# Attention-value product written straight into row layout: removal of the transposed PSUM stage, its SBUF copy and its semaphores

A Trainium2 kernel in raw Bass, reviewed for correctness before it was run.

## The reference

~~~python
import numpy as np
import jax
import jax.numpy as jnp
def _softmax(x, axis=-1):
    return jax.nn.softmax(x, axis=axis)
def _gelu(x):
    return jax.nn.gelu(x, approximate=True)
def _silu(x):
    return jax.nn.silu(x)
def _sigmoid(x):
    return jax.nn.sigmoid(x)
def _layernorm(x, axis=-1, eps=1e-05):
    m = jnp.mean(x, axis=axis, keepdims=True)
    v = jnp.var(x, axis=axis, keepdims=True)
    return (x - m) / jnp.sqrt(v + eps)
def _scatter_add(tgt, idx, src, axis=0):
    return tgt.at[idx].add(src)
def _segment_sum(src, seg, n):
    return jax.ops.segment_sum(src, seg, n)
kernel_name = 'mk_xattn_ffn_d1_seqx_r8_473591'
def setup_inputs(seed: int=0):
    np.random.seed(seed)
    _w = jnp.asarray
    def _rec_inputs():
        import jax
        import jax.numpy as jnp
        _rk = jax.random.key(seed)
        x = -0.0002928 + 1 * jax.random.normal(jax.random.fold_in(_rk, 1), (32, 64, 128), jnp.float32)
        _lenS = 64 - jax.random.randint(jax.random.fold_in(_rk, 7), (32,), 0, max(1, 64 // 4) + 1, jnp.int32)
        _lenS2 = 64 - jax.random.randint(jax.random.fold_in(_rk, 8), (32,), 0, max(1, 64 // 4) + 1, jnp.int32)
        _ctx_1024P = jax.random.normal(jax.random.fold_in(_rk, 11), (32, 16, 128), jnp.float32)
        _ctx_1024c = jax.random.dirichlet(jax.random.fold_in(_rk, 511), 0.3 * jnp.ones((16,), jnp.float32), (32, 64))
        _ctx_1024t = jnp.einsum('bsk,bkd->bsd', _ctx_1024c, _ctx_1024P)
        _ctx_1024t = _ctx_1024t * jax.lax.rsqrt(jnp.mean(jnp.square(_ctx_1024t)) + 1e-12) * 0.953939
        ctx_1024 = -1.39393e-06 + 0.999914 * (_ctx_1024t + 0.3 * jax.random.normal(jax.random.fold_in(_rk, 611), (32, 64, 128), jnp.float32))
        _validS = jnp.arange(64)[None, :] < _lenS[:, None]
        _validS2 = jnp.arange(64)[None, :] < _lenS2[:, None]
        _causal = jnp.tril(jnp.ones((64, 64), dtype=bool))
        mask_Bx1x1xS2_bk0 = jnp.logical_not(jnp.broadcast_to(_validS2[:, None, None, :], (32, 1, 1, 64)))
        return (x, ctx_1024, mask_Bx1x1xS2_bk0)
    x, ctx_1024, mask_Bx1x1xS2_bk0 = _rec_inputs()
    def _L0_xattn_setup():
        import jax, jax.numpy as jnp
        import numpy as np
        N_HEAD = 16
        NEG_INF = -1000000000.0
        key = jax.random.key(seed)
        ks = jax.random.split(key, 8)
        B, S, D = (2, 256, 128)
        q = jax.random.normal(ks[0], (B, S, D), dtype=jnp.float32)
        k = jax.random.normal(ks[1], (B, S, D), dtype=jnp.float32)
        v = jax.random.normal(ks[2], (B, S, D), dtype=jnp.float32)
        mask = jax.random.randint(ks[3], (B, 1, 1, S), 0, 2).astype(bool)
        init = (1.0 / np.sqrt(D)).astype(np.float32) if isinstance(np.sqrt(D), np.ndarray) else np.float32(1.0 / np.sqrt(D))
        Wq = jax.random.normal(ks[4], (D, D), dtype=jnp.float32) * init
        Wk = jax.random.normal(ks[5], (D, D), dtype=jnp.float32) * init
        Wv = jax.random.normal(ks[6], (D, D), dtype=jnp.float32) * init
        Wo = jax.random.normal(ks[7], (D, D), dtype=jnp.float32) * init
        return {'q': q, 'k': k, 'v': v, 'mask': mask, 'Wq': Wq, 'Wk': Wk, 'Wv': Wv, 'Wo': Wo}
    _L0_xattn_all = _L0_xattn_setup()
    _L0_xattn_in = {k: v for k, v in _L0_xattn_all.items() if k in ('Wq', 'Wk', 'Wv', 'Wo')}
    del _L0_xattn_all
    def _L0_ffn_setup():
        import jax, jax.numpy as jnp
        import numpy as np
        DIM = 128
        EXPERT_DIM = 64
        N_EXPERTS = 16
        TOPK = 2
        SHARED_HIDDEN = EXPERT_DIM * TOPK
        B, T = (4, 128)
        def _moe_forward(x, router_w, router_bias, up_proj, gate_proj, down_proj, sh_gate, sh_up, sh_down):
            Bb, Tt, D = x.shape
            flat = x.reshape(Bb * Tt, D)
            N = flat.shape[0]
            logits = flat @ router_w.T
            topk_scores, topk_idx = jax.lax.top_k(logits + router_bias, TOPK)
            topk_scores = jax.nn.softmax(topk_scores, axis=-1)
            combine = jnp.zeros((N, N_EXPERTS), flat.dtype)
            combine = combine.at[jnp.arange(N)[:, None], topk_idx].add(topk_scores)
            up_all = jnp.einsum('nd,kde->nke', flat, up_proj)
            gate_all = jnp.einsum('nd,kde->nke', flat, gate_proj)
            hidden = jax.nn.silu(gate_all) * up_all
            down_all = jnp.einsum('nke,ked->nkd', hidden, down_proj)
            out = jnp.einsum('nk,nkd->nd', combine, down_all)
            sh_hidden = jax.nn.silu(flat @ sh_gate.T) * (flat @ sh_up.T)
            out = out + sh_hidden @ sh_down.T
            return out.reshape(Bb, Tt, D)
        key = jax.random.key(seed)
        ks = jax.random.split(key, 9)
        std = 0.02
        return {'x': jax.random.normal(ks[0], (B, T, DIM), jnp.float32), 'router_w': jax.random.normal(ks[1], (N_EXPERTS, DIM), jnp.float32) * std, 'router_bias': jnp.zeros((N_EXPERTS,), jnp.float32), 'up_proj': jax.random.normal(ks[2], (N_EXPERTS, DIM, EXPERT_DIM), jnp.float32) * std, 'gate_proj': jax.random.normal(ks[3], (N_EXPERTS, DIM, EXPERT_DIM), jnp.float32) * std, 'down_proj': jax.random.normal(ks[4], (N_EXPERTS, EXPERT_DIM, DIM), jnp.float32) * std, 'sh_gate': jax.random.normal(ks[5], (SHARED_HIDDEN, DIM), jnp.float32) * std, 'sh_up': jax.random.normal(ks[6], (SHARED_HIDDEN, DIM), jnp.float32) * std, 'sh_down': jax.random.normal(ks[7], (DIM, SHARED_HIDDEN), jnp.float32) * std}
    _L0_ffn_all = _L0_ffn_setup()
    _L0_ffn_in = {k: v for k, v in _L0_ffn_all.items() if k in ('router_w', 'router_bias', 'up_proj', 'gate_proj', 'down_proj', 'sh_gate', 'sh_up', 'sh_down')}
    del _L0_ffn_all
    return {'x': x, 'ctx_1024': ctx_1024, 'mask_Bx1x1xS2_bk0': mask_Bx1x1xS2_bk0, 'L0_xattn_Wq': _L0_xattn_in['Wq'], 'L0_xattn_Wk': _L0_xattn_in['Wk'], 'L0_xattn_Wv': _L0_xattn_in['Wv'], 'L0_xattn_Wo': _L0_xattn_in['Wo'], 'L0_ffn_router_w': _L0_ffn_in['router_w'], 'L0_ffn_router_bias': _L0_ffn_in['router_bias'], 'L0_ffn_up_proj': _L0_ffn_in['up_proj'], 'L0_ffn_gate_proj': _L0_ffn_in['gate_proj'], 'L0_ffn_down_proj': _L0_ffn_in['down_proj'], 'L0_ffn_sh_gate': _L0_ffn_in['sh_gate'], 'L0_ffn_sh_up': _L0_ffn_in['sh_up'], 'L0_ffn_sh_down': _L0_ffn_in['sh_down']}
def reference(x, ctx_1024, mask_Bx1x1xS2_bk0, L0_xattn_Wq, L0_xattn_Wk, L0_xattn_Wv, L0_xattn_Wo, L0_ffn_router_w, L0_ffn_router_bias, L0_ffn_up_proj, L0_ffn_gate_proj, L0_ffn_down_proj, L0_ffn_sh_gate, L0_ffn_sh_up, L0_ffn_sh_down):
    import jax
    import jax.numpy as jnp
    def _L0_xattn_ref(q, k, v, mask, Wq, Wk, Wv, Wo):
        import jax, jax.numpy as jnp
        import numpy as np
        N_HEAD = 16
        NEG_INF = -1000000000.0
        B, S, D = q.shape
        dk = D // N_HEAD
        scale = dk ** (-0.5)
        def split_heads(x, W):
            return (x @ W.T).reshape(B, -1, N_HEAD, dk).transpose(0, 2, 1, 3)
        qh = split_heads(q, Wq)
        kh = split_heads(k, Wk)
        vh = split_heads(v, Wv)
        scores = jnp.einsum('bhqd,bhkd->bhqk', qh, kh) / scale
        scores = jnp.where(mask, NEG_INF, scores)
        attn = jax.nn.softmax(scores, axis=-1)
        ctx = jnp.einsum('bhqk,bhkd->bhqd', attn, vh)
        ctx = ctx.transpose(0, 2, 1, 3).reshape(B, S, D)
        return ctx @ Wo.T
    def _L0_ffn_ref(x, router_w, router_bias, up_proj, gate_proj, down_proj, sh_gate, sh_up, sh_down):
        import jax, jax.numpy as jnp
        import numpy as np
        DIM = 128
        EXPERT_DIM = 64
        N_EXPERTS = 16
        TOPK = 2
        SHARED_HIDDEN = EXPERT_DIM * TOPK
        B, T = (4, 128)
        def _moe_forward(x, router_w, router_bias, up_proj, gate_proj, down_proj, sh_gate, sh_up, sh_down):
            Bb, Tt, D = x.shape
            flat = x.reshape(Bb * Tt, D)
            N = flat.shape[0]
            logits = flat @ router_w.T
            topk_scores, topk_idx = jax.lax.top_k(logits + router_bias, TOPK)
            topk_scores = jax.nn.softmax(topk_scores, axis=-1)
            combine = jnp.zeros((N, N_EXPERTS), flat.dtype)
            combine = combine.at[jnp.arange(N)[:, None], topk_idx].add(topk_scores)
            up_all = jnp.einsum('nd,kde->nke', flat, up_proj)
            gate_all = jnp.einsum('nd,kde->nke', flat, gate_proj)
            hidden = jax.nn.silu(gate_all) * up_all
            down_all = jnp.einsum('nke,ked->nkd', hidden, down_proj)
            out = jnp.einsum('nk,nkd->nd', combine, down_all)
            sh_hidden = jax.nn.silu(flat @ sh_gate.T) * (flat @ sh_up.T)
            out = out + sh_hidden @ sh_down.T
            return out.reshape(Bb, Tt, D)
        return _moe_forward(x, router_w, router_bias, up_proj, gate_proj, down_proj, sh_gate, sh_up, sh_down)
    x = x + _L0_xattn_ref(_layernorm(x, axis=-1), ctx_1024, ctx_1024, mask_Bx1x1xS2_bk0, L0_xattn_Wq, L0_xattn_Wk, L0_xattn_Wv, L0_xattn_Wo)
    x = x + _L0_ffn_ref(_layernorm(x, axis=-1), L0_ffn_router_w, L0_ffn_router_bias, L0_ffn_up_proj, L0_ffn_gate_proj, L0_ffn_down_proj, L0_ffn_sh_gate, L0_ffn_sh_up, L0_ffn_sh_down)
    return x
_drawn_inputs = setup_inputs
def setup_inputs(seed=0):
    import zlib
    import numpy as np
    out = dict(_drawn_inputs(seed))
    spreads = {'L0_ffn_router_bias': (0.0, 0.8)}
    factors = {'L0_ffn_router_w': 8.0,
     'L0_ffn_up_proj': 8.0,
     'L0_ffn_gate_proj': 8.0,
     'L0_ffn_down_proj': 8.0,
     'L0_ffn_sh_gate': 8.0,
     'L0_ffn_sh_up': 8.0,
     'L0_ffn_sh_down': 8.0}
    for name, (base, spread) in spreads.items():
        noise = np.random.default_rng([zlib.crc32(name.encode()), seed]).standard_normal(out[name].shape)
        drawn = base * np.exp(spread * noise) if base else spread * noise
        out[name] = jnp.asarray(drawn.astype(out[name].dtype))
    for name, factor in factors.items():
        out[name] = (out[name] * factor).astype(out[name].dtype)
    return out
~~~

## The kernel before

This version passed the check below.

Parts that the change does not touch are left out, as marked.

~~~python
from contextlib import ExitStack
import numpy as np
import concourse.bass as bass
from concourse import mybir
F32 = mybir.dt.float32
F32R = mybir.dt.float32r
BF16 = mybir.dt.bfloat16
U8 = mybir.dt.uint8
U32 = mybir.dt.uint32
ALU = mybir.AluOpType
ACT = mybir.ActivationFunctionType
AX_X = mybir.AxisListType.X
P = 128
BATCHES, S, D = 32, 64, 128
HEADS, DK = 16, 8
TOKENS = BATCHES * S
TILES = TOKENS // P
BPT = P // S
HG = HEADS // 2
ROWS = HG * DK
PAIRS = HEADS // 2
DV = DK + 1
PW = 32
EXPERTS, E_DIM = 16, 64
EPAIRS = EXPERTS // 2
UNITS = EPAIRS + 1
GT = 4
GROUPS = TILES // GT
GN = GT * P
LN_EPS = 1e-5
W_MOE = 3 * UNITS * P
W_UNIT = 3 * P
W_STEP = W_MOE // TILES
W_FIRST = 4 * W_STEP
CB_BUFS = 4
SCORE_SCALE = float(DK) ** 0.5
def build_program(nc, x, x_t, ctx_t, mask_row, mask_half, mask_col, w_att, router_bias, w_moe, consts, out):
    stack = ExitStack()
    with stack:
        def sb(name, shape, dt=F32):
            return stack.enter_context(nc.sbuf_tensor(name, shape, dt))
        def sem(name):
            return stack.enter_context(nc.semaphore(name))
        consts_sb = sb("consts_sb", [P, P + HG + 2 + EXPERTS])
        ident_sb = consts_sb[:, 0:P]
        hmask_sb = consts_sb[:, P:P + HG]
        half_mask_sb = consts_sb[:, P + HG:P + HG + 2]
# ... lines 48 to 57 left out
        k_all = sb("k_all", [P, TILES, 2, S])
        v_all = sb("v_all", [P, TILES, BPT, PAIRS, 2, DV])
        xt2_hi = sb("xt2_hi", [P, TOKENS], F32R)
        xt2_lo = sb("xt2_lo", [P, TOKENS], F32R)
        comb_row = [sb(f"comb_row{h}", [P, P]) for h in range(2)]
        cb = [sb(f"cb{k}", [P, GN]) for k in range(CB_BUFS)]
        comb_dram = nc.dram_tensor("comb_rows", (2, EXPERTS, TOKENS // 2), F32, kind="Internal").ap()
# ... lines 65 to 81 left out
        neg_mean_sb = sb("neg_mean_sb", [P, P])
        wqc_sb = sb("wqc_sb", [P, D])
        stats1 = [sb(f"stats1_{p}", [P, GT, 6]) for p in range(2)]
        mv1 = [sb(f"mv1_{p}", [P, GT, 2]) for p in range(2)]
        rstd1 = [sb(f"rstd1_{p}", [P, GT]) for p in range(2)]
        veps1 = [sb(f"veps1_{p}", [P, GT]) for p in range(2)]
        exp_scale = sb("exp_scale", [P, TILES])
        neg_half = sb("neg_half", [P, GT])
        eps_sb = sb("eps_sb", [P, GT])
        pause = sb("pause", [P, 8])
        q_blk = [sb(f"q_blk{p}", [P, 2, BPT, S]) for p in range(2)]
        k_blk = [sb(f"k_blk{p}", [P, 2, HG, S]) for p in range(2)]
        v_blk = [sb(f"v_blk{p}", [P, BPT, PAIRS, PW]) for p in range(2)]
        pvt_sb = sb("pvt_sb", [P, 2 * P])
        smax = [sb(f"smax{p}", [P, HEADS]) for p in range(2)]
        prob = [sb(f"prob{p}", [P, HEADS * S]) for p in range(2)]
        prob_t = [sb(f"prob_t{p}", [P, PAIRS, P]) for p in range(2)]
        inv_den = [sb(f"inv_den{p}", [P, HEADS]) for p in range(2)]
        att = [sb(f"att{p}", [P, HEADS, DK]) for p in range(2)]
        att_t = [sb(f"att_t{p}", [P, P]) for p in range(2)]
        stats2 = [sb(f"stats2_{p}", [P, 6]) for p in range(2)]
        mv2 = [sb(f"mv2_{p}", [P, 2]) for p in range(2)]
        veps2 = [sb(f"veps2_{p}", [P, 1]) for p in range(2)]
        neg_mean2 = [sb(f"neg_mean2_{p}", [P, 1]) for p in range(2)]
        bias2 = [sb(f"bias2_{p}", [P, 1]) for p in range(2)]
        rstd2 = [sb(f"rstd2_{p}", [P, 1]) for p in range(2)]
# ... lines 108 to 124 left out
        banks = [stack.enter_context(nc.psum_tensor(f"bank{i}", [P, GN], F32)) for i in range(8)]
# ... lines 126 to 147 left out
        s_kmean = sem("s_kmean")
        s_k_raw = sem("s_k_raw")
        s_ctxv0 = sem("s_ctxv0")
        s_zero = [sem(f"s_zero{h}") for h in range(2)]
# ... lines 152 to 159 left out
        s_v = sem("s_v")
        s_v_sb = sem("s_v_sb")
        s_q = sem("s_q")
        s_q_sb = sem("s_q_sb")
        s_k = sem("s_k")
        s_k_sb = sem("s_k_sb")
        s_blk = sem("s_blk")
        s_vblk = sem("s_vblk")
        s_score = [sem(f"s_score{g}") for g in range(2)]
        s_max = [sem(f"s_max{g}") for g in range(2)]
        s_sub = [sem(f"s_sub{g}") for g in range(2)]
        s_exp = [sem(f"s_exp{g}") for g in range(2)]
        s_pt = [sem(f"s_pt{h}") for h in range(2)]
        s_pt_sb = [sem(f"s_pt_sb{h}") for h in range(2)]
        s_pvt = sem("s_pvt")
        s_pvt_sb = sem("s_pvt_sb")
        s_pv = sem("s_pv")
        s_vwide = sem("s_vwide")
        s_iden = sem("s_iden")
        s_att = sem("s_att")
        s_at = sem("s_at")
        s_at_sb = sem("s_at_sb")
        s_wo = sem("s_wo")
        s_x1 = sem("s_x1")
        s_stat2 = sem("s_stat2")
        s_mv2 = sem("s_mv2")
        s_veps2 = sem("s_veps2")
        s_rstd2 = sem("s_rstd2")
        s_nmean2 = sem("s_nmean2")
        s_bias2 = sem("s_bias2")
# ... lines 190 to 216 left out
        s_moe_sb = sem("s_moe_sb")
        s_yt = sem("s_yt")
        s_y = sem("s_y")
        s_out = sem("s_out")
        x_view = x.rearrange("(t p) d -> p t d", p=P)
        out_view = out.rearrange("(t p) d -> p t d", p=P)
        wqc_ps = banks[0][:, 0:D]
        v_ps, q_ps = banks[2:4]
        k_ps = [banks[1], banks[4]]
        count_ps = banks[7]
        score_ps = banks[5:7]
        pt_ps = [banks[7], banks[0]]
        pvt_ps = banks[1][:, 0:2 * P]
        pv_ps = banks[1][:, 2 * P:]
        at_ps, wo_ps, tail_ps = (bank[:, 0:P] for bank in banks[2:5])
        gate_ps = [banks[5], banks[7]]
        up_ps = [banks[6], banks[0]]
        ct_ps = banks[2][:, 2 * P:3 * P]
        moe_ps = banks[3]
        yt_ps = banks[4]
        yt_half = [banks[4], banks[1]]
        LEAD, TRAIL = -1, 3
        STEPS = 4
        def peel(step, t):
            step(t, t % 2, lambda lag: 0 <= t - lag < TILES)
        def pipeline(eng, step):
# ... lines 243 to 247 left out
            with eng.Fori(0, bodies) as i:
                for k in range(STEPS):
                    step(i * STEPS + (start + k), (start + k) % 2, lambda lag: True)
            for t in range(end, TILES):
                peel(step, t)
# ... lines 253 to 278 left out
        def combined(eng, ops, half, written):
# ... lines 280 to 282 left out
            for k, dst in ((0, comb[half]), (1, comb_b[half])):
                last = ops.tensor_tensor(dst[:, :, :], dst[:, :, :],
                                         w_top[:, tiles, k].rearrange("p (o t) -> p o t", o=1)
                                         .broadcast_to([P, EXPERTS, TILES // 2]), ALU.mult)
            last.then_inc(written, 1)
            eng.wait_ge(written, 1)
            ops.tensor_tensor(comb[half][:, :, :], comb[half][:, :, :], comb_b[half][:, :, :], ALU.add).then_inc(written, 1)
# ... lines 290 to 294 left out
        def _(sp):
# ... lines 296 to 328 left out
                    weights_of_pair(g, pair)
                    if pair == EPAIRS - 2 and g > 0:
                        result_out(g - 1)
            for h in range(2):
                result_out(GROUPS - 1 + h)
            sp.wait_ge(s_out, 16 * (GROUPS + 1))
        @block.gpsimd
        def _(pool):
            nc.gpsimd.memset(half_sb[:, :], 0.5).then_inc(s_half, 1)
            nc.gpsimd.memset(neg_half[:, :], -0.5).then_inc(s_half, 1)
            nc.gpsimd.memset(eps_sb[:, :], LN_EPS).then_inc(s_half, 1)
            nc.gpsimd.memset(neg_mean_sb[:, :], -1.0 / D).then_inc(s_half, 1)
            for p in range(2):
                nc.gpsimd.memset(v_blk[p][:, :, :, :].rearrange("p b j w -> p (b j w)"), 0.0).then_inc(s_vwide, 1)
            nc.gpsimd.memset(v_all[:, TILES // 2:, :, :, :, :].rearrange("p t b j e d -> p (t b j e d)"), 0.0)\
                .then_inc(s_zero[1], 1)
            pool.wait_ge(s_half, 4)
            def rstd1_of(g):
                p = g % 2
                tiles = slice(g * GT, (g + 1) * GT)
                pool.wait_ge(s_veps1, g + 1)
                nc.gpsimd.tensor_tensor(rstd1[p][:, :], veps1[p][:, :], neg_half[:, :], ALU.pow).then_inc(s_rstd1, 1)
                pool.wait_ge(s_rstd1, g + 1)
                pool.wait_ge(s_any, 2)
                nc.gpsimd.tensor_tensor(exp_scale[:, tiles], rstd1[p][:, :], any_scale[:, tiles],
                                        ALU.mult).then_inc(s_escale, 1)
            def mask_ctx(g):
                cols = slice(g * GN, (g + 1) * GN)
                pool.wait_ge(s_ctxt[g], 16)
                pool.wait_ge(s_share_row, g + 1)
                nc.gpsimd.tensor_tensor(ctxt_sb[:, cols], ctxt_sb[:, cols], share_row[:, cols],
                                        ALU.mult).then_inc(s_ctxv, 1)
            def q_block(t, p, first):
                if not first:
                    pool.wait_ge(s_score[1], t - 1)
                nc.gpsimd.tensor_tensor(
                    q_blk[p][:, :, :, :],
                    q_all[:, bass.ds(t, 1), :, :].rearrange("p o g (c s) -> p (o g) c s", c=1).broadcast_to([P, 2, BPT, S]),
                    half_mask_sb.rearrange("p (o b e) -> p o b e", o=1, e=1).broadcast_to([P, 2, BPT, S]), ALU.mult)
            def k_blocks(t, p):
                for g in range(2):
                    last = nc.gpsimd.tensor_tensor(
                        k_blk[p][:, g, :, :],
                        k_all[:, bass.ds(t, 1), g, :].broadcast_to([P, HG, S]),
                        hmask_sb.rearrange("p (h o) -> p h o", o=1).broadcast_to([P, HG, S]), ALU.mult)
                last.then_inc(s_blk, 1)
            mask_ctx(1)
            pool.wait_ge(s_const, 16)
            pool.wait_ge(s_q_sb, 1)
            pool.wait_ge(s_k_sb, 1)
            q_block(0, 0, first=True)
            k_blocks(0, 0)
            mask_ctx(2)
            rstd1_of(0)
            mask_ctx(3)
            q_block(1, 1, first=True)
            k_blocks(1, 1)
            LOW_WEIGHTS = ((0, 1, 2), (3, 4), (5, 6), (7, 8))
            def low_weights(u):
                cols = slice(u * W_UNIT, (u + 1) * W_UNIT)
                pool.wait_ge(s_w_hi, min(TILES, -(-(u + 1) * W_UNIT // W_STEP)))
                nc.gpsimd.tensor_tensor(w_lo[:, cols], w_moe_sb[:, cols], w_hi[:, cols].bitcast(F32),
                                        ALU.subtract).then_inc(s_w_lo, 1)
            def step(t, p, on):
                if isinstance(t, int) and t <= TRAIL:
                    pool.wait_ge(s_q_sb, (t + 2) // GT + 1)
                    pool.wait_ge(s_k_sb, (t + 2) // GT + 1)
                if on(-2):
                    q_block(t + 2, p, first=False)
                if on(2):
                    pool.wait_ge(s_mv2, t - 1)
                    nc.gpsimd.tensor_tensor(veps2[p][:, :], mv2[p][:, 1:2], eps_sb[:, 0:1], ALU.add).then_inc(s_veps2, 1)
                    pool.wait_ge(s_veps2, t - 1)
                    nc.gpsimd.tensor_tensor(rstd2[p][:, :], veps2[p][:, :], neg_half[:, 0:1],
                                            ALU.pow).then_inc(s_rstd2, 1)
                    pool.wait_ge(s_rstd2, t - 1)
                    pool.wait_ge(s_nmean2, t - 1)
                    nc.gpsimd.tensor_tensor(bias2[p][:, :], neg_mean2[p][:, :], rstd2[p][:, :], ALU.mult).then_inc(s_bias2, 1)
                if on(-2):
                    k_blocks(t + 2, p)
                    if isinstance(t, int) and t < GROUPS - 1:
                        rstd1_of(t + 1)
                    if isinstance(t, int) and t == TRAIL:
                        pool.wait_ge(s_q_sb, GROUPS)
                        pool.wait_ge(s_k_sb, GROUPS)
                elif t - (TILES - 2) < len(LOW_WEIGHTS):
# ... lines 415 to 422 left out
            for t in range(TILES, TILES + TRAIL):
                peel(step, t)
            combined(pool, nc.gpsimd, 1, s_route[1])
        @block.scalar
        def _(act):
# ... lines 428 to 430 left out
            act.wait_ge(s_half, 1)
            nc.scalar.copy(pause[:, 0:1], half_sb[:, 0:1])
            act.dma_start(mrow8[:, GN:], mask_row[:, GN:].broadcast_to([P, TOKENS - GN])).then_inc(s_mask_row[1], 16)
            for g in range(1, GROUPS):
                cols = slice(g * GN, (g + 1) * GN)
                act.dma_start(xt_sb[:, cols], x_t[:, cols]).then_inc(s_xtin[g], 16)
                if g == 1:
                    for b in range(BPT):
                        act.dma_start(mhalf8[b * ROWS:(b + 1) * ROWS, :, :].rearrange("p t s -> p (t s)"),
                                      mask_half[b:b + 1, :].broadcast_to([ROWS, TILES * S])).then_inc(s_mask_half, 16)
            act.dma_start(bias_sb[:, :], router_bias.broadcast_to([P, EXPERTS])).then_inc(s_bias, 16)
            act.wait_ge(s_wqc, 1)
            nc.scalar.copy(wqc_sb[:, :], wqc_ps).then_inc(s_wqc_sb, 1)
            def shares():
                act.wait_ge(s_share, 1)
                for h in range(2):
                    act.wait_ge(s_zero[h], 1)
                for e in range(2):
                    rows = slice(e * S, (e + 1) * S)
                    nc.scalar.copy(
                        v_all[rows, :, :, :, e, DK].rearrange("p t b j -> p (t b) j"),
                        share_key[rows, :].rearrange("p (c o) -> p c o", o=1).broadcast_to([S, BATCHES, PAIRS]))\
                        .then_inc(s_vden, 1)
            def queries_out(g):
                act.wait_ge(s_q, g + 1)
                nc.scalar.copy(q_all[:, g * GT:(g + 1) * GT, :, :].rearrange("p t g s -> p g t s"),
                               q_ps[:, :].rearrange("p (g t s) -> p g t s", g=2, t=GT)).then_inc(s_q_sb, 1)
            def keys_out(g):
                act.wait_ge(s_k, g + 1)
                nc.scalar.copy(k_all[:, g * GT:(g + 1) * GT, :, :].rearrange("p t g s -> p g t s"),
                               k_ps[g % 2][:, :].rearrange("p (g t s) -> p g t s", g=2, t=GT)).then_inc(s_k_raw, 1)
            def values_out(g):
                act.wait_ge(s_v, g + 1)
                for b in range(BPT):
                    for e in range(2):
                        last = nc.scalar.copy(
                            v_all[e * S:(e + 1) * S, g * GT:(g + 1) * GT, b, :, e, 0:DK],
                            v_ps[b * S:(b + 1) * S, :].rearrange("p (t j e d) -> p t j e d", t=GT, e=2, d=DK)[:, :, :, e, :])
                last.then_inc(s_v_sb, 1)
            def step(t, p, on):
                q = 1 - p
                if isinstance(t, int) and t == TILES - 4:
                    tanh_of(0)
                if isinstance(t, int) and t == TILES - 1:
                    weights_to_sbuf(0)
                if isinstance(t, int) and t == 0:
                    act.wait_ge(s_wmoe[0], 16)
                if isinstance(t, int) and t == TRAIL:
                    act.wait_ge(s_wmoe[1], 16)
                if on(-1):
                    if isinstance(t, int) and t < 0:
                        act.wait_ge(s_vwide, 2)
                        act.wait_ge(s_vden, 2)
                        act.wait_ge(s_v_sb, 1)
                    elif isinstance(t, int) and t == 0:
                        act.wait_ge(s_v_sb, GROUPS)
                    nc.scalar.copy(v_blk[q][:, :, :, 0:2 * DV].rearrange("p b j w -> p (b j) w"),
                                   v_all[:, bass.ds(t + 1, 1), :, :, :, :].rearrange("p o b j e d -> p (o b j) (e d)"))\
                        .then_inc(s_vblk, 1)
                if on(0):
                    cols = bass.ds(t * W_STEP, W_STEP)
                    nc.scalar.copy(w_hi[:, cols], w_moe_sb[:, cols]).then_inc(s_w_hi, 1)
                def transposed(h):
                    act.wait_ge(s_pt[h], t + 1)
                    nc.scalar.copy(prob_t[p][:, h * GT:(h + 1) * GT, :],
                                   pt_ps[h][:, :].rearrange("p (j q) -> p j q", q=P)).then_inc(s_pt_sb[h], 1)
                def exponentials(g):
                    act.wait_ge(s_escale, min((t + 1) // GT + 1, GROUPS) if isinstance(t, int) else GROUPS)
                    act.wait_ge(s_sub[g], t + 2)
# ... lines 500 to 507 left out
                if on(1):
                    act.wait_ge(s_at, t)
                    nc.scalar.copy(att_t[q][:, :], at_ps[:, 0:P]).then_inc(s_at_sb, 1)
                if on(0):
                    transposed(1)
                if on(2):
                    act.wait_ge(s_xt2, t - 1)
                    cols = bass.ds((t - 2) * P, P)
                    nc.scalar.copy(xt2[p][:, :], tail_ps[:, 0:P])
                    nc.scalar.copy(xt2_hi[:, cols], tail_ps[:, 0:P]).then_inc(s_xt2_hi, 1)
                if on(-1):
                    exponentials(0)
                if on(0):
                    act.wait_ge(s_pvt, t + 1)
                    nc.scalar.copy(pvt_sb[:, :], pvt_ps).then_inc(s_pvt_sb, 1)
                if on(-1):
                    exponentials(1)
            def weights_to_sbuf(half):
                act.wait_ge(s_ct, half + 1)
                nc.scalar.copy(comb_row[half][:, :], ct_ps).then_inc(s_ct_sb, 1)
            def tanh_of(half):
                tiles = slice(half * TILES // 2, (half + 1) * TILES // 2)
                act.wait_ge(s_top_f, (half + 1) * TILES // 2)
                nc.scalar.activation(half_tanh[:, tiles], gap[:, tiles], ACT.Tanh, scale=0.5).then_inc(s_tanh, 1)
                act.wait_ge(s_tanh, half + 1)
                for k, sign in ((0, -0.5), (1, 0.5)):
                    last = nc.scalar.activation(w_top[:, tiles, k], half_tanh[:, tiles], ACT.Identity, scale=sign,
                                                bias=half_sb[:, 0:1])
                last.then_inc(s_w_top, 1)
            for g in range(GROUPS):
                queries_out(g)
# ... lines 539 to 550 left out
            def high_part(g, m):
# ... lines 552 to 555 left out
                for cols in hid_pieces(g, m):
                    nc.scalar.copy(hid_hi[k][:, cols], hid[k][:, cols]).then_inc(s_hid_hi, 1)
            def slot(g, m):
                if m == 2 and exists(g, m, back=UNITS):
                    act.wait_ge(s_down, g * UNITS)
                    nc.scalar.copy(moe_t[:, :], moe_ps[:, :]).then_inc(s_moe_sb, 1)
                if exists(g, m):
                    silu(g, m)
# ... lines 564 to 579 left out
            for h in range(2):
                cols = slice(h * GN // 2, (h + 1) * GN // 2)
                nc.scalar.copy(moe_t[:, cols], moe_ps[:, cols]).then_inc(s_moe_sb, 1)
        @block.vector
        def _(dve):
            def norm1(g, p):
# ... lines 586 to 589 left out
                for i in range(GT):
                    last = nc.vector.bn_aggr(mv1[p][:, i, :], stats1[p][:, i, :])
                last.then_inc(s_mv1, 1)
                dve.wait_ge(s_mv1, g + 1)
                if g >= 2:
# ... lines 595 to 601 left out
            dve.wait_ge(s_half, 4)
            nc.vector.tensor_tensor(centre[:, :], ident_sb, neg_mean_sb[:, :], ALU.add).then_inc(s_centre, 1)
            dve.wait_ge(s_nvalid, 1)
            nc.vector.tensor_scalar(share_top[:, :], count_ps[:, 0:BATCHES], 0.0, 1.0, ALU.is_equal,
# ... lines 606 to 634 left out
            def keys(g):
                p = g % 2
                tiles = slice(g * GT, (g + 1) * GT)
                dve.wait_ge(s_k_raw, g + 1)
                nc.vector.tensor_reduce(key_sum[p][:, :, :], k_all[:, tiles, :, :], AX_X, ALU.add).then_inc(s_ksum, 1)
                dve.wait_ge(s_ksum, g + 1)
# ... lines 641 to 653 left out
            def experts_marked(half):
# ... lines 655 to 658 left out
                for k, dst in ((0, comb[half]), (1, comb_b[half])):
                    last = nc.vector.tensor_tensor(
                        dst[:, :, :], iota_bc, top_f[:, tiles, k].rearrange("p (o t) -> p o t", o=1).broadcast_to(shape),
                        ALU.is_equal)
                last.then_inc(s_marked, 1)
            def step(t, p, on):
                q = 1 - p
# ... lines 666 to 694 left out
                if on(3):
                    dve.wait_ge(s_top_i, t - 2)
                    nc.vector.tensor_copy(top_f[:, tile, :].rearrange("p o k -> p (o k)"),
                                          top_i[q][:, 0:2]).then_inc(s_top_f, 1)
                def row_max(g):
                    dve.wait_ge(s_score[g], t + 2)
                    nc.vector.tensor_reduce(smax[q][:, g * HG:(g + 1) * HG],
                                            score_ps[g][:, :].rearrange("p (h s) -> p h s", s=S), AX_X,
                                            ALU.max).then_inc(s_max[g], 1)
                if on(-1):
                    row_max(0)
                if on(1):
                    pv = pv_ps.rearrange("p (j w) -> p j w", w=PW)[:, :, 0:2 * DV].rearrange("p j (e d) -> p j e d", e=2)
                    dve.wait_ge(s_pv, t)
                    nc.vector.reciprocal(inv_den[q][:, :].rearrange("p (j e) -> p j e", e=2), pv[:, :, :, DK]).then_inc(s_iden, 1)
                    dve.wait_ge(s_iden, t)
                    nc.vector.tensor_tensor(
                        att[q][:, :, :].rearrange("p (j e) d -> p j e d", e=2), pv[:, :, :, 0:DK],
                        inv_den[q][:, :].rearrange("p (j e o) -> p j e o", e=2, o=1).broadcast_to([P, PAIRS, 2, DK]),
                        ALU.mult).then_inc(s_att, 1)
                if on(-1):
                    for g in range(2):
                        if g == 1:
                            row_max(1)
                        dve.wait_ge(s_max[g], t + 2)
# ... lines 720 to 792 left out
            for h in range(2):
                rows = x_sb[:, last_half(h), :]
                dve.wait_ge(s_yt, GROUPS + h)
                nc.vector.tensor_tensor(rows, yt_half[h][:, 0:GN // 2].rearrange("p (t d) -> p t d", d=D), rows,
                                        ALU.add).then_inc(s_y, 1)
        @block.tensor
        def _(pe):
            def keep_busy(products):
                for _ in range(products):
                    nc.tensor.matmul(score_ps[0][:, 0:P], half_sb[:, :], half_sb[:, :], start=True, stop=True)
            pe.wait_ge(s_half, 1)
            keep_busy(9)
            pe.wait_ge(s_valid, 1)
            nc.tensor.matmul(count_ps[:, 0:BATCHES], half_sb[:, :], valid_key[:, :], start=True,
                             stop=True).then_inc(s_nvalid, 1)
            keep_busy(5)
            pe.wait_ge(s_centre, 1)
            pe.wait_ge(s_wproj, 16)
            nc.tensor.matmul(wqc_ps, centre[:, :], wq_sb, start=True, stop=True).then_inc(s_wqc, 1)
            def heads_of(out, w, src, g):
                cols = src[:, g * GN:(g + 1) * GN].rearrange("p (t b s) -> p t b s", b=BPT, s=S)
                for hg in range(2):
                    for b in range(BPT):
                        last = nc.tensor.matmul(out[b * ROWS:(b + 1) * ROWS, hg * GT * S:(hg + 1) * GT * S],
                                                w[:, hg * ROWS:(hg + 1) * ROWS], cols[:, :, b, :], start=True, stop=True)
                return last
            def queries(g):
                if g == 0:
                    pe.wait_ge(s_wqc_sb, 1)
                else:
                    pe.wait_ge(s_q_sb, g)
                pe.wait_ge(s_xtin[g], 16)
                heads_of(q_ps, wqc_sb, xt_sb, g).then_inc(s_q, 1)
            def keys_values(g):
                if g == 0:
                    pe.wait_ge(s_ctxv0, 1)
                else:
                    pe.wait_ge(s_ctxv, g)
                if g >= 2:
                    pe.wait_ge(s_k_raw, g - 1)
                heads_of(k_ps[g % 2], wk_sb, ctxt_sb, g).then_inc(s_k, 1)
                if g > 0:
                    pe.wait_ge(s_v_sb, g)
                for i in range(GT):
                    c = g * GN + i * P
                    last = nc.tensor.matmul(v_ps[:, i * P:(i + 1) * P], ctxt_sb[:, c:c + P], wv_sb, start=True, stop=True)
                last.then_inc(s_v, 1)
            def values_as_rows(t):
                pe.wait_ge(s_pvt_sb, t + 1)
                for g in range(2):
                    last = nc.tensor.transpose(pv_ps[:, g * P:(g + 1) * P], pvt_sb[:, g * P:(g + 1) * P], ident_sb)
                last.then_inc(s_pv, 1)
            def attention_transposed(t, p):
                pe.wait_ge(s_att, t + 1)
                nc.tensor.transpose(at_ps, att[p][:, :, :].rearrange("p h d -> p (h d)"), ident_sb).then_inc(s_at, 1)
            def output_projection(t, p):
                pe.wait_ge(s_at_sb, t + 1)
                nc.tensor.matmul(wo_ps, att_t[p][:, :], wo_sb, start=True, stop=True).then_inc(s_wo, 1)
            def norm_transposed(t, p):
                pe.wait_ge(s_xn2, t + 1)
                if not (isinstance(t, int) and t < 1):
                    pe.wait_ge(s_logit_sb, t)
                nc.tensor.transpose(tail_ps, xn2[p][:, :], ident_sb).then_inc(s_xt2, 1)
            def router(t, p):
                pe.wait_ge(s_xt2_hi, t + 1)
                nc.tensor.matmul(tail_ps[:, 0:EXPERTS], xt2[p][:, :], wr_sb, start=True, stop=True).then_inc(s_logit, 1)
            def step(t, p, on):
                q = 1 - p
                once = isinstance(t, int)
                def transposes(h):
                    pe.wait_ge(s_exp[h], t + 1)
                    for j in range(GT):
                        c = (h * GT + j) * P
                        last = nc.tensor.transpose(pt_ps[h][:, j * P:(j + 1) * P], prob[p][:, c:c + P], ident_sb)
                    last.then_inc(s_pt[h], 1)
                def values(h):
                    pe.wait_ge(s_pt_sb[h], t + 1)
                    for c in range(GT):
                        j = h * GT + c
                        for b in range(BPT):
                            last = nc.tensor.matmul(
                                pvt_ps[c * PW:(c + 1) * PW, h * P + b * S:h * P + (b + 1) * S], v_blk[p][:, b, j, :],
                                prob_t[p][:, j, b * S:(b + 1) * S], start=True, stop=True, tile_position=(0, c * PW))
                    return last
                def scores(g):
                    if not (once and t < 0):
                        pe.wait_ge(s_sub[g], t + 1)
                    nc.tensor.matmul(score_ps[g][:, :], q_blk[q][:, g, :, :].rearrange("p b s -> p (b s)"),
                                     k_blk[q][:, g, :, :].rearrange("p h s -> p (h s)"), start=True,
                                     stop=True).then_inc(s_score[g], 1)
                if on(-1):
                    pe.wait_ge(s_blk, t + 2)
                    scores(0)
                else:
                    pe.wait_ge(s_sub[0], TILES)
                    gate(0, 0)
                    weights_as_rows(0)
                if on(1):
                    if once and t == 1:
                        pe.wait_ge(s_v_sb, GROUPS)
                        pe.wait_ge(s_q_sb, GROUPS)
                        pe.wait_ge(s_k_raw, GROUPS)
                    values_as_rows(t - 1)
                if on(0):
                    transposes(0)
                if on(-1):
                    scores(1)
                else:
                    pe.wait_ge(s_sub[1], TILES)
                    up(0, 0)
                if on(1):
                    if once and t == TILES - 1:
                        pe.wait_ge(s_ct_sb, 1)
                    attention_transposed(t - 1, q)
                if on(0):
                    transposes(1)
                if on(2):
                    norm_transposed(t - 2, p)
                if on(1):
                    output_projection(t - 1, q)
                if on(0):
                    if once and t == 0:
                        pe.wait_ge(s_k_raw, GROUPS - 1)
                    pe.wait_ge(s_vblk, t + 1)
                    values(0)
                    values(1).then_inc(s_pvt, 1)
                if on(2):
                    router(t - 2, p)
            for g in range(GROUPS):
                queries(g)
                if g == GROUPS - 2:
                    peel(step, LEAD)
                keys_values(g)
            def three_products(out, w_parts, moving_parts, start, stop):
                (wh, wl), (mh, ml) = w_parts, moving_parts
                for k, (w, moving) in enumerate(((wh, mh), (wh, ml), (wl, mh))):
                    last = nc.tensor.matmul(out, w, moving, start=start and k == 0, stop=stop and k == 2)
                return last
            def sums_as_rows():
                for k in range(GT):
                    last = nc.tensor.transpose(yt_ps[:, k * P:(k + 1) * P], moe_t[:, k * P:(k + 1) * P], ident_sb)
                last.then_inc(s_yt, 1)
            def weights_as_rows(half):
                pe.wait_ge(s_route[half], 2)
                nc.tensor.transpose(ct_ps, comb[half][:, :, :].rearrange("p e t -> p (e t)"), ident_sb).then_inc(s_ct, 1)
            def gate(g, m):
                n, r = g * UNITS + m, m % 2
# ... lines 940 to 945 left out
                three_products(gate_ps[r][:, :], (w_slice(w_hi, m, 0), w_slice(w_lo, m, 0)), x_parts(g),
                               True, True).then_inc(s_gate, 1)
            def up(g, m):
                n, r = g * UNITS + m, m % 2
                if exists(g, m, back=2):
                    pe.wait_ge(s_hid_u, n - back_to_buffer(m) + 1)
                three_products(up_ps[r][:, :], (w_slice(w_hi, m, 1), w_slice(w_lo, m, 1)), x_parts(g),
                               True, True).then_inc(s_up, 1)
            def x_parts(g):
                return xt2_hi[:, bass.ds(g * GN, GN)], xt2_lo[:, bass.ds(g * GN, GN)]
# ... lines 956 to 962 left out
            def down(g, m):
                n = g * UNITS + m
                if exists(g, m, back=2):
# ... lines 966 to 968 left out
                    if isinstance(g, int) and (g, m) == (0, 2):
                        pe.wait_ge(s_x1, TILES)
                    for h, cols in enumerate(hid_pieces(g, m - 1)):
                        pe.wait_ge(s_hid_lo, n - 1 + h)
                        last = three_products(moe_ps[:, cols], (w_slice(w_hi, u, 2), w_slice(w_lo, u, 2)),
                                              (hid_hi[u % 3][:, cols], hid_lo[u % 3][:, cols]), u == 0,
                                              u == UNITS - 1 and cols.stop == GN)
                    last.then_inc(s_down, 1)
                    if u == 0 and exists(g, m, back=UNITS):
                        sums_as_rows()
            pipeline(pe, step)
            gate(0, 1)
            values_as_rows(TILES - 1)
            up(0, 1)
            attention_transposed(TILES - 1, 1)
            gate(0, 2)
            norm_transposed(TILES - 2, 0)
            output_projection(TILES - 1, 1)
            router(TILES - 2, 0)
            up(0, 2)
            down(0, 2)
            gate(0, 3)
            norm_transposed(TILES - 1, 1)
            up(0, 3)
            down(0, 3)
            router(TILES - 1, 1)
            expert_slots(pe, slot, 4)
            for h in range(2):
                pe.wait_ge(s_moe_sb, GROUPS + h)
                for k in range(GT // 2):
                    c = (h * GT // 2 + k) * P
                    last = nc.tensor.transpose(yt_half[h][:, k * P:(k + 1) * P], moe_t[:, c:c + P], ident_sb)
                last.then_inc(s_yt, 1)
def host_layout(inputs):
    a = {k: np.asarray(v) for k, v in inputs.items()}
# ... lines 1004 to 1019 left out
    iota = np.tile(np.arange(EXPERTS, dtype=np.float32), (P, 1))
    return {
        "x": c(a["x"].reshape(TOKENS, D)), "x_t": c(a["x"].reshape(TOKENS, D).T), "ctx_t": c(ctx.T),
        "mask_row": c(mask.reshape(1, TOKENS)),
        "mask_half": c(mask.reshape(TILES, BPT, S).transpose(1, 0, 2).reshape(BPT, TILES * S)),
        "mask_col": c(np.concatenate([mask.reshape(TILES, P).T, np.concatenate([key_rows, key_rows], axis=0)], axis=1)),
        "w_att": c(w_att), "router_bias": c(a["L0_ffn_router_bias"].reshape(1, EXPERTS)), "w_moe": c(w_moe),
        "consts": c(np.concatenate([ident, head_mask, half_mask, iota], axis=1)),
    }
def kernel(**inputs):
# ... lines 1030 to 1033 left out
    args = {n: nc.dram_tensor(n, a.shape, mybir.dt.from_np(a.dtype), kind="ExternalInput").ap()
            for n, a in arrays.items()}
    out = nc.dram_tensor("out", (TOKENS, D), F32, kind="ExternalOutput").ap()
# ... lines 1037 to 1040 left out
~~~

## The change

The change shortens the attention pipeline of each tile. The probabilities become the stationary operand and the value block becomes the moving one, so each product lands as `[64 queries, 18]` directly in `pv_ps`. The ScalarE copy through `pvt_sb`, the two PE transposes per tile, the 32-wide padding of `v_blk` and its memsets, and the semaphores `s_pvt`, `s_pvt_sb` and `s_vwide` all go away. VectorE reads `pv_ps` as a dense `(j e d)` layout and still waits on `s_pv`, which `values(1)` now increments.

~~~diff
--- before.py
+++ after.py
@@ -19,9 +19,8 @@
 HG = HEADS // 2
 ROWS = HG * DK
 PAIRS = HEADS // 2
 DV = DK + 1
-PW = 32
 EXPERTS, E_DIM = 16, 64
 EPAIRS = EXPERTS // 2
 UNITS = EPAIRS + 1
 GT = 4
@@ -90,10 +89,9 @@
         eps_sb = sb("eps_sb", [P, GT])
         pause = sb("pause", [P, 8])
         q_blk = [sb(f"q_blk{p}", [P, 2, BPT, S]) for p in range(2)]
         k_blk = [sb(f"k_blk{p}", [P, 2, HG, S]) for p in range(2)]
-        v_blk = [sb(f"v_blk{p}", [P, BPT, PAIRS, PW]) for p in range(2)]
-        pvt_sb = sb("pvt_sb", [P, 2 * P])
+        v_blk = [sb(f"v_blk{p}", [P, BPT, PAIRS, 2 * DV]) for p in range(2)]
         smax = [sb(f"smax{p}", [P, HEADS]) for p in range(2)]
         prob = [sb(f"prob{p}", [P, HEADS * S]) for p in range(2)]
         prob_t = [sb(f"prob_t{p}", [P, PAIRS, P]) for p in range(2)]
         inv_den = [sb(f"inv_den{p}", [P, HEADS]) for p in range(2)]
@@ -170,12 +168,9 @@
         s_sub = [sem(f"s_sub{g}") for g in range(2)]
         s_exp = [sem(f"s_exp{g}") for g in range(2)]
         s_pt = [sem(f"s_pt{h}") for h in range(2)]
         s_pt_sb = [sem(f"s_pt_sb{h}") for h in range(2)]
-        s_pvt = sem("s_pvt")
-        s_pvt_sb = sem("s_pvt_sb")
         s_pv = sem("s_pv")
-        s_vwide = sem("s_vwide")
         s_iden = sem("s_iden")
         s_att = sem("s_att")
         s_at = sem("s_at")
         s_at_sb = sem("s_at_sb")
@@ -225,10 +220,9 @@
         k_ps = [banks[1], banks[4]]
         count_ps = banks[7]
         score_ps = banks[5:7]
         pt_ps = [banks[7], banks[0]]
-        pvt_ps = banks[1][:, 0:2 * P]
-        pv_ps = banks[1][:, 2 * P:]
+        pv_ps = banks[1][:, 0:PAIRS * 2 * DV]
         at_ps, wo_ps, tail_ps = (bank[:, 0:P] for bank in banks[2:5])
         gate_ps = [banks[5], banks[7]]
         up_ps = [banks[6], banks[0]]
         ct_ps = banks[2][:, 2 * P:3 * P]
@@ -337,10 +331,8 @@
             nc.gpsimd.memset(half_sb[:, :], 0.5).then_inc(s_half, 1)
             nc.gpsimd.memset(neg_half[:, :], -0.5).then_inc(s_half, 1)
             nc.gpsimd.memset(eps_sb[:, :], LN_EPS).then_inc(s_half, 1)
             nc.gpsimd.memset(neg_mean_sb[:, :], -1.0 / D).then_inc(s_half, 1)
-            for p in range(2):
-                nc.gpsimd.memset(v_blk[p][:, :, :, :].rearrange("p b j w -> p (b j w)"), 0.0).then_inc(s_vwide, 1)
             nc.gpsimd.memset(v_all[:, TILES // 2:, :, :, :, :].rearrange("p t b j e d -> p (t b j e d)"), 0.0)\
                 .then_inc(s_zero[1], 1)
             pool.wait_ge(s_half, 4)
             def rstd1_of(g):
@@ -478,14 +470,13 @@
                 if isinstance(t, int) and t == TRAIL:
                     act.wait_ge(s_wmoe[1], 16)
                 if on(-1):
                     if isinstance(t, int) and t < 0:
-                        act.wait_ge(s_vwide, 2)
                         act.wait_ge(s_vden, 2)
                         act.wait_ge(s_v_sb, 1)
                     elif isinstance(t, int) and t == 0:
                         act.wait_ge(s_v_sb, GROUPS)
-                    nc.scalar.copy(v_blk[q][:, :, :, 0:2 * DV].rearrange("p b j w -> p (b j) w"),
+                    nc.scalar.copy(v_blk[q][:, :, :, :].rearrange("p b j w -> p (b j) w"),
                                    v_all[:, bass.ds(t + 1, 1), :, :, :, :].rearrange("p o b j e d -> p (o b j) (e d)"))\
                         .then_inc(s_vblk, 1)
                 if on(0):
                     cols = bass.ds(t * W_STEP, W_STEP)
@@ -516,11 +507,8 @@
                     nc.scalar.copy(xt2[p][:, :], tail_ps[:, 0:P])
                     nc.scalar.copy(xt2_hi[:, cols], tail_ps[:, 0:P]).then_inc(s_xt2_hi, 1)
                 if on(-1):
                     exponentials(0)
-                if on(0):
-                    act.wait_ge(s_pvt, t + 1)
-                    nc.scalar.copy(pvt_sb[:, :], pvt_ps).then_inc(s_pvt_sb, 1)
                 if on(-1):
                     exponentials(1)
             def weights_to_sbuf(half):
                 act.wait_ge(s_ct, half + 1)
@@ -703,9 +691,9 @@
                                             ALU.max).then_inc(s_max[g], 1)
                 if on(-1):
                     row_max(0)
                 if on(1):
-                    pv = pv_ps.rearrange("p (j w) -> p j w", w=PW)[:, :, 0:2 * DV].rearrange("p j (e d) -> p j e d", e=2)
+                    pv = pv_ps.rearrange("p (j e d) -> p j e d", e=2, d=DV)
                     dve.wait_ge(s_pv, t)
                     nc.vector.reciprocal(inv_den[q][:, :].rearrange("p (j e) -> p j e", e=2), pv[:, :, :, DK]).then_inc(s_iden, 1)
                     dve.wait_ge(s_iden, t)
                     nc.vector.tensor_tensor(
@@ -836,13 +824,8 @@
                 for i in range(GT):
                     c = g * GN + i * P
                     last = nc.tensor.matmul(v_ps[:, i * P:(i + 1) * P], ctxt_sb[:, c:c + P], wv_sb, start=True, stop=True)
                 last.then_inc(s_v, 1)
-            def values_as_rows(t):
-                pe.wait_ge(s_pvt_sb, t + 1)
-                for g in range(2):
-                    last = nc.tensor.transpose(pv_ps[:, g * P:(g + 1) * P], pvt_sb[:, g * P:(g + 1) * P], ident_sb)
-                last.then_inc(s_pv, 1)
             def attention_transposed(t, p):
                 pe.wait_ge(s_att, t + 1)
                 nc.tensor.transpose(at_ps, att[p][:, :, :].rearrange("p h d -> p (h d)"), ident_sb).then_inc(s_at, 1)
             def output_projection(t, p):
@@ -870,10 +853,12 @@
                     for c in range(GT):
                         j = h * GT + c
                         for b in range(BPT):
                             last = nc.tensor.matmul(
-                                pvt_ps[c * PW:(c + 1) * PW, h * P + b * S:h * P + (b + 1) * S], v_blk[p][:, b, j, :],
-                                prob_t[p][:, j, b * S:(b + 1) * S], start=True, stop=True, tile_position=(0, c * PW))
+                                pv_ps[b * S:(b + 1) * S, j * 2 * DV:(j + 1) * 2 * DV],
+                                prob_t[p][:, j, b * S:(b + 1) * S],
+                                v_blk[p][:, b, j, :],
+                                start=True, stop=True)
                     return last
                 def scores(g):
                     if not (once and t < 0):
                         pe.wait_ge(s_sub[g], t + 1)
@@ -886,14 +871,12 @@
                 else:
                     pe.wait_ge(s_sub[0], TILES)
                     gate(0, 0)
                     weights_as_rows(0)
-                if on(1):
-                    if once and t == 1:
-                        pe.wait_ge(s_v_sb, GROUPS)
-                        pe.wait_ge(s_q_sb, GROUPS)
-                        pe.wait_ge(s_k_raw, GROUPS)
-                    values_as_rows(t - 1)
+                if once and t == 1:
+                    pe.wait_ge(s_v_sb, GROUPS)
+                    pe.wait_ge(s_q_sb, GROUPS)
+                    pe.wait_ge(s_k_raw, GROUPS)
                 if on(0):
                     transposes(0)
                 if on(-1):
                     scores(1)
@@ -914,9 +897,9 @@
                     if once and t == 0:
                         pe.wait_ge(s_k_raw, GROUPS - 1)
                     pe.wait_ge(s_vblk, t + 1)
                     values(0)
-                    values(1).then_inc(s_pvt, 1)
+                    values(1).then_inc(s_pv, 1)
                 if on(2):
                     router(t - 2, p)
             for g in range(GROUPS):
                 queries(g)
@@ -977,9 +960,8 @@
                     if u == 0 and exists(g, m, back=UNITS):
                         sums_as_rows()
             pipeline(pe, step)
             gate(0, 1)
-            values_as_rows(TILES - 1)
             up(0, 1)
             attention_transposed(TILES - 1, 1)
             gate(0, 2)
             norm_transposed(TILES - 2, 0)
~~~

## The check

The check is the build for the chip, then a run in the instruction-level simulator with its race detector on. The run must end, and the outputs must be finite and agree with the reference within bounds. The ways it can end:

A. it passes
B. a data race: two accesses to the same memory (SBUF, PSUM or DRAM) that nothing orders, a PSUM bank conflict among them
C. a semaphore race: a wait that different increments can meet, or an increment or clear that is not ordered with a wait and can change what the wait sees
D. deadlock or hang: instructions wait on each other for ever, whether the build finds the cycle, the simulator stops, or the run times out
E. NaN or inf turns up in an output or on the way
F. wrong values: finite, but they differ from the reference by more than the check allows
G. a read of memory that was never written or still holds another tile's data, or an access out of bounds
H. the build refuses the kernel: no space, an operand or instruction that the hardware rules do not allow, or a check of the builder such as low-precision accumulation
I. the chip stops the program with an error

## The review, before the run

**Layout and numerics.** `prob_t[p][:, j, b*S:(b+1)*S]` is `[128 (e,key), 64 queries]` and `v_blk[p][:, b, j, :]` is `[128 (e,key), 18]`. The product is therefore `[64, 18]` at rows `b*S` and columns `j*18`. The off-head entries of `v_all` are zeroed (`s_zero`), so the two heads of a pair stay separate. `pv` splits as `(j e d)` with `d=DV`, and the denominator remains at `DK`. This is the same head order as before. Safe.

**Build rules.** Outputs start at partition 0 or 64 with 64 stationary columns, the form `heads_of` already uses without `tile_position`. 144 fp32 columns fit in one bank. Every product is a single `start=True, stop=True`, so clearing the bank's status bits loses no partial sum. Safe.

**Uninitialised reads.** `v_blk` is now 18 wide and the ScalarE copy fills all of it. Dropping the memset and `s_vwide` is sound.

**Bank 1 (`pv_ps`).** VectorE reads tile t-1 in its step t. PE overwrites it with `values` of tile t, after `attention_transposed(t-1, q)` has waited for `s_att >= t`, which the last VectorE read increments. The earlier use as `k_ps[0]` ends at group 2, covered by `pe.wait_ge(s_k_raw, GROUPS - 1)` at t = 0. Safe.

**Counts.** `s_pv` gets one increment per tile, 16 in all. VectorE waits for `s_pv >= t`, at most 16. The t = 1 waits moved out of `if on(1)`, which was true there anyway. No cycle seen: the operands of `values(t)` need only `s_pt_sb` and `s_vblk`.

**`prob_t`.** ScalarE rewrites `prob_t[p]` in step t after `s_pt[h] >= t + 1`. PE issues those transposes after `values` of t-2, and PE completes matmuls in program order (the Trainium skill, "TensorE: Matmul & The Clock Gate"). Safe without `s_pvt`.

**`v_blk`, the least trusted place.** In step t ScalarE writes `v_blk[q]` for tile t+1. Its last reader is PE's `values` of tile t-1, same parity, in PE step t-1. Before the change, ScalarE step t-1 ran `act.wait_ge(s_pvt, t + 1)`, with that step's t, so the write came after the reads. That wait is gone.

What remains of ScalarE's recurring waits before the write in the lines shown, all from step t-1:
- `s_pt[0]`, `s_pt[1] >= t`: transposes of tile t-1, issued before `values(0)`.
- `s_at >= t-1`: `attention_transposed(t-2)`, also before.
- `s_xt2 >= t-2`: `norm_transposed(t-3)`, also before.
- `s_sub[g] >= t+1`: VectorE step t-1, which follows `s_score[g]` for tile t, from matmuls issued before `values`. In that step VectorE waits only for `s_pv >= t-1`, the previous tile.
- `s_escale`: norm-1 work on the Pool engine.

The router signal does not rescue it. VectorE handles logits three tiles back (`if on(3)`), so its step t-1 knows the router of tile t-4, which PE ran in step t-2.

With numbers: ScalarE step 1 writes `v_blk[0]` for tile 2. PE step 0 reads `v_blk[0]` in `values(0)` and `values(1)`. ScalarE has seen `s_pt[1] >= 1` and `s_sub[1] >= 2`, both satisfiable with PE stopped just before `values`. `s_vblk` orders only write before read, not the reuse. Engines order only through semaphores (the Trainium skill, "Trainium Architecture — The Big Picture"). Two exponentials lie in between and probably let PE finish in time, so values may come out right, but no edge exists. The fault recurs on every later trip.

The hidden lines of `exponentials` and the VectorE step could hold a later PE wait, but the visible lag structure makes that unlikely.

Chances: A 8%, B 86%, C 1%, D 1%, E 0.5%, F 1%, G 0.5%, H 2%, I 0%.

Forecast: B

## The result

The version failed with a data race.

~~~text
RaceCondition: Single-core race (core 0)
WRITE(v_blk0) without proper synchronization with prior op READ(v_blk0) which is PE instruction #77, but this WRITE is only synchronized with PE instructions through #76.
Prior Instruction I-2034 :  PE Matmult wait:S[s_pt_sb0]>=1 out=[dt.float32@bank1_set:[[512, 64], [1, 18]]] in=[dt.float32@v_blk0_set:[[288, 128], [1, 18]], dt.float32@prob_t0_set:[[1024, 128], [1, 64]]] start_tensor_calc=True stop_tensor_calc=True tile_size=(128, 64) tile_position=(0, 0) 
Current Instruction I-594 : ACT TensorCopy out=[dt.float32@v_blk0_set:[[288, 128], [1, 288]]] in=[dt.float32@v_all_set+576:[[4608, 128], [1, 288]]]  update:S[s_vblk]++1
~~~

## The repair

A later version passed the same check. Against the failing version:

~~~diff
--- before.py
+++ after.py
@@ -469,18 +469,20 @@
                     act.wait_ge(s_wmoe[0], 16)
                 if isinstance(t, int) and t == TRAIL:
                     act.wait_ge(s_wmoe[1], 16)
                 if on(-1):
                     if isinstance(t, int) and t < 0:
                         act.wait_ge(s_vden, 2)
                         act.wait_ge(s_v_sb, 1)
                     elif isinstance(t, int) and t == 0:
                         act.wait_ge(s_v_sb, GROUPS)
+                    if not (isinstance(t, int) and t < 1):
+                        act.wait_ge(s_pv, t)
                     nc.scalar.copy(v_blk[q][:, :, :, :].rearrange("p b j w -> p (b j) w"),
                                    v_all[:, bass.ds(t + 1, 1), :, :, :, :].rearrange("p o b j e d -> p (o b j) (e d)"))\
                         .then_inc(s_vblk, 1)
                 if on(0):
                     cols = bass.ds(t * W_STEP, W_STEP)
                     nc.scalar.copy(w_hi[:, cols], w_moe_sb[:, cols]).then_inc(s_w_hi, 1)
                 def transposed(h):
                     act.wait_ge(s_pt[h], t + 1)
                     nc.scalar.copy(prob_t[p][:, h * GT:(h + 1) * GT, :],
~~~

## Why

**The fault.** `v_blk` has two buffers, and ScalarE refills one of them in each step with this copy:

`nc.scalar.copy(v_blk[q][:, :, :, :].rearrange("p b j w -> p (b j) w"),`

In step t the copy holds tile t+1 and goes to `v_blk[q]`, the buffer that PE's products read for tile t-1. ScalarE must therefore know that `values` of tile t-1 is finished. `s_vblk` tells PE that the buffer is filled, and nothing tells ScalarE that it is free again.

Before the change that signal existed only as a side effect. In every step with `on(0)` ScalarE ran `act.wait_ge(s_pvt, t + 1)` to fetch `pvt_ps`. `s_pvt` rose with the last product of `values(1)`, so by the next step's `v_blk` copy the products had been read out. The change removed the copy into `pvt_sb` and took that wait with it. The increment survived as `values(1).then_inc(s_pv, 1)`, but in the lines shown only VectorE waited on `s_pv`.

**The message, counted.**
- A tile occupies 2·8·18 = 288 elements per partition of `v_all`. The write reads from `v_all_set+576`, which is tile 2, so it belongs to ScalarE step 1 with q = 0.
- The read carries `wait:S[s_pt_sb0]>=1`, so t = 0. Its output begins at offset 0 of bank 1 and its `v_blk0` input at offset 0. It is the first product of `values(0)`, with j = 0 and b = 0.
- PE's matmuls and transposes, counted from one:
  - 9 + 1 + 5 + 1 = 16 in the opening
  - 4·4 for queries, reaching 32
  - 4·8 for keys and values, reaching 64
  - 2 scores in the lead step, reaching 66
  - in step 0, one score, four transposes, one score and four transposes, reaching 76

Number 76 is the last transpose of `transposes(1)`, the one that raises `s_pt[1]`. Number 77 is the first product. ScalarE waits for `s_pt[1] >= 1` in `transposed(1)` of step 0, and no later wait carries it further. That is the "only synchronized with PE instructions through #76" of the message.

**The repair.** It adds two lines before the copy:

`if not (isinstance(t, int) and t < 1):`
`act.wait_ge(s_pv, t)`

`s_pv` reaches t when the last product of tile t-1 completes, and PE's matmuls complete in program order. All sixteen reads of the buffer are then over. The guard leaves out steps -1 and 0, which fill the two buffers for the first time and have no earlier reader. In the rolled loop t is not an `int`, so every trip waits.

The wait closes no cycle, since the repaired run ended. Of ScalarE's signals, the products of tile t-1 themselves wait for `s_pt_sb` from ScalarE step t-1 and `s_vblk` from step t-2, both before the new wait in ScalarE's code order.

This is a cure, since it restores the missing order between reader and writer. The diff contains nothing else, and the run passed with the new product layout, the dense `pv_ps` and the removed memsets unchanged. Those parts were not at fault.

**Not settled.** The tool stopped at the first pair, so no run lists the later trips. The code shown has the same gap in each of them. No output of the failing version is shown, so whether its values came out wrong is unknown.

## On a chip

Yes, it could do harm: if PE fell behind, ScalarE would put tile 2's values into `v_blk[0]` while the products of tile 0 still read it, giving finite wrong results with no wait to prevent it. The Trainium skill ("Trainium Architecture — The Big Picture") says that engines synchronise only through semaphores and calls unsynchronised access to the same memory a real hazard. Whether the timing would ever expose it on a chip is not shown.

## The review in hindsight

The review was right, down to the write and the group of reads it conflicts with: "ScalarE step 1 writes `v_blk[0]` for tile 2. PE step 0 reads `v_blk[0]` in `values(0)` and `values(1)`."

The deciding step was to treat the deleted `act.wait_ge(s_pvt, t + 1)` as a guard on a second buffer as well as the partner of the deleted copy. The review then listed the recurring waits that the shown lines leave to ScalarE and argued that `s_pt[1] >= 1` and `s_sub[1] >= 2` are "both satisfiable with PE stopped just before `values`". The tool's #76 is exactly that point.

It also followed the indirect routes, through VectorE's `s_sub` and through the router, before ruling them out. Its finding that `prob_t` stays ordered without `s_pvt` rests on the code: PE issues the transposes that raise `s_pt[h]` after `values` of t-2. The repaired run does not test that finding by itself, since the new wait on `s_pv` comes before the `prob_t` writes and covers those reads too.

No real flaw stands out. Its remaining doubt about a hidden wait in `exponentials` could not be settled from the lines shown; the tool's message settles it for this pair.

## What to carry to other kernels

When a stage is deleted together with its semaphore, list every buffer whose reuse the deleted wait protected, not only the data that the stage carried. For each double-buffered tile, look for two edges: filled before read, and read before refilled. Write down the highest instruction of the reading engine that the writer's remaining waits prove finished, and compare it with the last read. If an increment already rides on the last of the reads, consider a wait on it in the writing engine before each refill, then check that the reads before it are finished too, that no other reader remains and that the wait closes no cycle. The first fill of each buffer has no earlier reader to wait for, unless its memory had an earlier use.
